# A change to a kernel

A Trainium2 kernel in Tile for eight cores. Each change is traced through the code before it is run; then its result is given, and at the end why.

## The inputs

From the reference program:

~~~python
kernel_name = 'mk_hybrid_d1_jaxref_r8_67dea5'
~~~

The reference program's inputs, by name, type and shape, before any split over the cores:

~~~text
L0_attn_a_x: bfloat16 [8, 512, 128]
L0_attn_a_Wi: bfloat16 [128, 512]
L0_attn_a_bi: bfloat16 [512]
L0_attn_a_Wx: bfloat16 [256, 384]
L0_attn_a_bx: bfloat16 [384]
L0_attn_a_Wdt: bfloat16 [64, 256]
L0_attn_a_bdt: bfloat16 [256]
L0_attn_a_A_log: bfloat16 [256, 64]
L0_attn_a_Dp: bfloat16 [256]
L0_attn_a_Wo: bfloat16 [256, 128]
L0_attn_a_bo: bfloat16 [128]
L0_attn_a_gamma: bfloat16 [128]
L0_attn_a_beta: bfloat16 [128]
L0_attn_b_Lambda_re: bfloat16 [64]
L0_attn_b_Lambda_im: bfloat16 [64]
L0_attn_b_B: bfloat16 [64, 128, 2]
L0_attn_b_C: bfloat16 [128, 64, 2]
L0_attn_b_D: bfloat16 [128]
L0_attn_b_log_step: bfloat16 [64, 1]
L0_ffn_Wg: bfloat16 [128, 8]
L0_ffn_W1: bfloat16 [8, 128, 256]
L0_ffn_W2: bfloat16 [8, 128, 256]
L0_ffn_W3: bfloat16 [8, 256, 128]
~~~

## The kernel

This version passes the check below. Parts that the changes do not touch are left out, as marked.

~~~python
import math
import concourse.bass as bass
import concourse.tile as tile
from concourse import mybir
BF = mybir.dt.bfloat16
FP16 = mybir.dt.float16
F32 = mybir.dt.float32
ALU = mybir.AluOpType
# ... lines 9 to 15 stand in the diff
def input_shard_spec():
    return {"L0_attn_a_x": (("core_a", "core_b", "hbm"), None, None)}
def kernel(tc, ins, outs):
    nc = tc.nc
    V, S, P, T, SY = nc.vector, nc.scalar, nc.gpsimd, nc.tensor, nc.sync
    g = {k[3:]: v for k, v in ins.items()}
    out = outs[0]
    from contextlib import ExitStack
    with ExitStack() as es, nc.allow_non_contiguous_dma(reason="small parameter loads"):
# ... lines 25 to 210 stand in the diff
        wg = ct([128, NE], BF, "wg")
        bsb = ct([128, 2 * D], BF, "bsb")
        csb = ct([128, 2 * NS], BF, "csb")
# ... lines 214 to 287 stand in the diff
            V.memset(COS[:, 0:1], 1.0)
            V.memset(SIN[:, 0:1], 0.0)
            cc = ct([128, 10, 2], F32, "s5_cc")
            V.tensor_copy(out=cc[:, 0, :], in_=cs[:])
            ln_ = 1
            for k in range(9):
                ck, sk = cc[:, k, 0:1], cc[:, k, 1:2]
                n_ = ln_
                t1 = wk.tile([128, 256], F32, name="s5t")
                V.tensor_scalar(out=t1[:, :n_], in0=SIN[:, :n_], scalar1=sk, scalar2=None, op0=ALU.mult)
                V.scalar_tensor_tensor(out=COS[:, n_:2 * n_], in0=COS[:, :n_], scalar=ck, in1=t1[:, :n_], op0=ALU.mult, op1=ALU.subtract)
                t2 = wk.tile([128, 256], F32, name="s5t")
                V.tensor_scalar(out=t2[:, :n_], in0=COS[:, :n_], scalar1=sk, scalar2=None, op0=ALU.mult)
                V.scalar_tensor_tensor(out=SIN[:, n_:2 * n_], in0=SIN[:, :n_], scalar=ck, in1=t2[:, :n_], op0=ALU.mult, op1=ALU.add)
                t3 = wk.tile([128, 1], F32, name="s5s")
                V.tensor_tensor(out=t3[:], in0=sk, in1=sk, op=ALU.mult)
                V.scalar_tensor_tensor(out=cc[:, k + 1, 0:1], in0=ck, scalar=ck, in1=t3[:], op0=ALU.mult, op1=ALU.subtract)
                V.scalar_tensor_tensor(out=cc[:, k + 1, 1:2], in0=ck, scalar=2.0, in1=sk, op0=ALU.mult, op1=ALU.mult)
                ln_ *= 2
            fre, fim, nr, ni, den, t_ = sm("fre"), sm("fim"), sm("nr"), sm("ni"), sm("den"), sm("t_")
            lim = sm("lim")
            V.tensor_copy(out=lim[:], in_=lp[:, 1:2])
            V.tensor_scalar(out=nr[:], in0=cs[:, 0:1], scalar1=rho[:], scalar2=-1.0, op0=ALU.mult, op1=ALU.add)
            V.tensor_tensor(out=ni[:], in0=cs[:, 1:2], in1=rho[:], op=ALU.mult)
            V.tensor_tensor(out=den[:], in0=lre[:], in1=lre[:], op=ALU.mult)
            V.scalar_tensor_tensor(out=den[:], in0=lim[:], scalar=lim[:], in1=den[:], op0=ALU.mult, op1=ALU.add)
            V.reciprocal(out=den[:], in_=den[:])
            V.tensor_tensor(out=t_[:], in0=ni[:], in1=lim[:], op=ALU.mult)
            V.scalar_tensor_tensor(out=fre[:], in0=nr[:], scalar=lre[:], in1=t_[:], op0=ALU.mult, op1=ALU.add)
            V.tensor_tensor(out=fre[:], in0=fre[:], in1=den[:], op=ALU.mult)
            V.tensor_tensor(out=t_[:], in0=nr[:], in1=lim[:], op=ALU.mult)
            V.scalar_tensor_tensor(out=fim[:], in0=ni[:], scalar=lre[:], in1=t_[:], op0=ALU.mult, op1=ALU.subtract)
            V.tensor_tensor(out=fim[:], in0=fim[:], in1=den[:], op=ALU.mult)
            co = ct([128, 4], F32, "s5_co")
            for ps_, cols in ((slice(0, 64), (fre, (fim, -1.0), fim, fre)), (slice(64, 128), (fim, fre, (fre, -1.0), fim))):
                for j, it in enumerate(cols):
                    if isinstance(it, tuple):
                        V.tensor_scalar(out=co[ps_, j:j + 1], in0=it[0][ps_, :], scalar1=it[1], scalar2=None, op0=ALU.mult)
                    else:
                        V.tensor_copy(out=co[ps_, j:j + 1], in_=it[ps_, :])
            b3 = bsb[:].rearrange("p (h r) -> p h r", r=2)
            bbT = ct([128, 2, 128], F32, "bbT")
            psbb = mm_ps([128, 2, 128])
            for j in range(2):
                t1 = wk.tile([128, D], F32, name="s5b")
                bb = wk.tile([128, D], F32, name="s5bb")
                V.tensor_scalar(out=t1[:], in0=b3[:, :, 0], scalar1=co[:, 2 * j:2 * j + 1], scalar2=None, op0=ALU.mult)
                V.scalar_tensor_tensor(out=bb[:], in0=b3[:, :, 1], scalar=co[:, 2 * j + 1:2 * j + 2], in1=t1[:], op0=ALU.mult, op1=ALU.add)
                T.transpose(psbb[:, j, :], bb[:], identf[:])
            V.tensor_copy(out=bbT[:], in_=psbb[:])
            c3 = csb[:].rearrange("h (p r) -> h p r", r=2)
            c2 = ct([128, 2, 2, NS], F32, "c2")
            V.tensor_copy(out=c2[:, 0, 0, :], in_=c3[:, :, 0])
            V.tensor_scalar(out=c2[:, 0, 1, :], in0=c3[:, :, 1], scalar1=-1.0, scalar2=None, op0=ALU.mult)
            V.tensor_copy(out=c2[:, 1, 0, :], in_=c2[:, 0, 1, :])
            V.tensor_scalar(out=c2[:, 1, 1, :], in0=c3[:, :, 0], scalar1=-1.0, scalar2=None, op0=ALU.mult)
            ccT = ct([128, 2, 128], F32, "ccT")
            pscc = mm_ps([128, 2, 128])
            for j in range(2):
                T.transpose(pscc[:, j, :], c2[:, j].rearrange("p a n -> p (a n)"), identf[:])
            V.tensor_copy(out=ccT[:], in_=pscc[:])
            dgD = ct([128, 128], F32, "dgD")
            V.tensor_scalar(out=dgD[:], in0=identf[:], scalar1=dvec[:], scalar2=None, op0=ALU.mult)
            rho_t = ct([128, CT], F32, "rho_t")
            V.memset(rho_t[:], 1.0)
            V.tensor_scalar(out=rho_t[:], in0=rho_t[:], scalar1=rho[:], scalar2=None, op0=ALU.mult)
            return COS, SIN, bbT, ccT, dgD, rho_t
        def bstats(x_in):
            st = wk.tile([128, 6], F32, name="ln_st1")
            mv = xp.tile([128, 2], F32, name="ln_mv1")
            V.bn_stats(out=st[:], in_=x_in)
            V.bn_aggr(out=mv[:], in_=st[:])
            return mv
        def rstd(mv):
            lv = wk.tile([128, 1], F32, name="ln_lv1")
            rs = xp.tile([128, 1], F32, name="ln_rs1")
            S.activation(out=lv[:], in_=mv[:, 1:2], func=ACT.Ln, bias=eps[:])
            S.activation(out=rs[:], in_=lv[:], func=ACT.Exp, scale=-0.5)
            return rs
# ... lines 367 to 373 stand in the diff
            T.matmul(pz[:], onesf[:], borf[:], start=True, stop=False)
            for h in range(2):
                T.matmul(pz[:], yT[:, h, :], wof[:, h, :], start=False, stop=(h == 1))
            z = xp.tile([128, D], F32, name="z")
            V.tensor_tensor(out=z[:], in0=pz[:], in1=xn[:, c, :], op=ALU.add)
            X[c, "z"], X[c, "zmv"] = z, bstats(z[:])
        def st_x1(c):
            z, mv = X[c, "z"], X[c, "zmv"]
            rs = rstd(mv)
            zn = wk.tile([128, D], F32, name="zn")
            V.tensor_scalar(out=zn[:], in0=z[:], scalar1=mv[:, 0:1], scalar2=rs[:], op0=ALU.subtract, op1=ALU.mult)
            V.tensor_tensor(out=zn[:], in0=zn[:], in1=gam[:], op=ALU.mult)
            x1 = xp.tile([128, D], F32, name="x1")
            V.tensor_tensor(out=x1[:], in0=zn[:], in1=xb[:, c, :], op=ALU.add)
            X[c, 1], X[c, "mv1"] = x1, bstats(x1[:])
        def st_gate(c, k):
            x_in, mv = X[c, k], X[c, f"mv{k}"]
            rs = rstd(mv)
            xf = wk.tile([128, D], F32, name="xf")
            V.tensor_scalar(out=xf[:], in0=x_in[:], scalar1=mv[:, 0:1], scalar2=rs[:], op0=ALU.subtract, op1=ALU.mult)
            pst = mm_ps([128, 128])
            T.transpose(pst[:], xf[:], identf[:])
            xh = xp.tile([128, 128], FP16, name="xh")
            xl = xp.tile([128, 128], FP16, name="xl")
            V.tensor_copy(out=xh[:], in_=pst[:])
            V.tensor_tensor(out=xl[:], in0=pst[:], in1=xh[:], op=ALU.subtract)
            psl = mm_ps([128, NE])
            T.matmul(psl[:], xh[:], wg[:], start=True, stop=False)
            T.matmul(psl[:], xl[:], wg[:], start=False, stop=True)
            lg = xp.tile([128, NE], F32, name="lg")
            V.tensor_copy(out=lg[:], in_=psl[:])
            m8 = xp.tile([128, 8], F32, name="m8")
            V.max(out=m8[:], in_=lg[:])
            nm = xp.tile([128, 1], F32, name="nm")
            V.tensor_scalar(out=nm[:], in0=m8[:, 0:1], scalar1=-1.0, scalar2=None, op0=ALU.mult)
            X[c, k, "f"] = (xh, xl, lg, m8, nm)
        def st_w(c, k):
            xh, xl, lg, m8, nm = X[c, k, "f"]
            ex = wk.tile([128, NE], F32, name="ex")
            S.activation(out=ex[:], in_=lg[:], func=ACT.Exp, bias=nm[:])
            em = wk.tile([128, NE], F32, name="em")
            V.scalar_tensor_tensor(out=em[:], in0=lg[:], scalar=m8[:, 1:2], in1=ex[:], op0=ALU.is_ge, op1=ALU.mult)
            sm_ = wk.tile([128, 1], F32, name="smx")
            V.reduce_sum(out=sm_[:], in_=em[:], axis=mybir.AxisListType.X)
            V.reciprocal(out=sm_[:], in_=sm_[:])
            wv = xp.tile([128, NE], F32, name="wv")
            V.tensor_scalar(out=wv[:], in0=em[:], scalar1=sm_[:], scalar2=None, op0=ALU.mult)
            X[c, k, "w"] = wv
        def st_hid(c, k):
# ... lines 423 to 451 left out
            if k == 1:
                x2 = xp.tile([128, D], F32, name="x2")
                V.tensor_tensor(out=x2[:], in0=pso[:], in1=X[c, 1][:], op=ALU.add)
                X[c, 2], X[c, "mv2"] = x2, bstats(x2[:])
            else:
                V.tensor_tensor(out=outc[:, c, :], in0=pso[:], in1=X[c, 3][:], op=ALU.add)
        def st_s5(c):
            COS, SIN, bbT, ccT, dgD, rho_t = X["s5"]
            x2, mv = X[c, 2], X[c, "mv2"]
            rs = rstd(mv)
            un = wk.tile([128, D], F32, name="un")
            V.tensor_scalar(out=un[:], in0=x2[:], scalar1=mv[:, 0:1], scalar2=rs[:], op0=ALU.subtract, op1=ALU.mult)
            pst = mm_ps([128, 128])
            T.transpose(pst[:], un[:], identf[:])
            unT = wk.tile([128, 128], F32, name="unT")
            V.tensor_copy(out=unT[:], in_=pst[:])
            psv = mm_ps([128, 2, CT])
            for j in range(2):
                T.matmul(psv[:, j, :], bbT[:, j, :], unT[:], start=True, stop=True)
            v1 = wk.tile([128, CT], F32, name="v1")
            v2 = wk.tile([128, CT], F32, name="v2")
            tsl = slice(c * CT, (c + 1) * CT)
            V.tensor_tensor(out=v1[:], in0=psv[:, 0, :], in1=COS[:, tsl], op=ALU.mult)
            V.tensor_tensor(out=v2[:], in0=psv[:, 1, :], in1=SIN[:, tsl], op=ALU.mult)
            V.tensor_tensor(out=v1[:], in0=v1[:], in1=v2[:], op=ALU.add)
            zz = wk.tile([128, CT], F32, name="zz")
            V.tensor_tensor_scan(out=zz[:], data0=rho_t[:], data1=v1[:],
                                 initial=(0.0 if c == 0 else X["zz"][:, CT - 1:CT]), op0=ALU.mult, op1=ALU.add)
            X["zz"] = zz
            zc = wk.tile([128, 2, CT], F32, name="zc")
            P.tensor_tensor(out=zc[:, 0, :], in0=zz[:], in1=COS[:, tsl], op=ALU.mult)
            V.tensor_tensor(out=zc[:, 1, :], in0=zz[:], in1=SIN[:, tsl], op=ALU.mult)
            psy = mm_ps([128, D])
            T.matmul(psy[:], unT[:], dgD[:], start=True, stop=False)
            for j in range(2):
                T.matmul(psy[:], zc[:, j, :], ccT[:, j, :], start=False, stop=(j == 1))
            x3 = xp.tile([128, D], F32, name="x3")
            V.tensor_tensor(out=x3[:], in0=psy[:], in1=x2[:], op=ALU.add)
            X[c, 3], X[c, "mv3"] = x3, bstats(x3[:])
        sched = {}
        def at(pos, *fns):
            sched.setdefault(pos, []).extend(fns)
        def silu_batch(items):
            def f():
                for c, k in items:
# ... lines 497 to 544 stand in the diff
            for f in sched[pos]:
                f()
        wes.close()
        fin = es.enter_context(tc.tile_pool(name="fin", bufs=1, reuse_waits="tile"))
        every = fin.tile([128, 8, NCH * D], BF, name="every")
        mine = outc[:].rearrange("p c d -> p (c d)")
        with tc.collective(replica_groups=[list(range(8))], shared_outs=[every[:]], sems=1) as ccx:
            (recv,) = ccx.sems
            ccx.remote_dma_broadcast_einops(every[:], mine, remote_sem=recv, repeat="R p f -> S p R f")
            ccx.wait_inc(recv, 16, acquire=[every[:]])
        for r in range(8):
            (SY, S)[r % 2].dma_start(out=out[r].rearrange("(c p) d -> p c d", p=128),
                                     in_=every[:, r, :].rearrange("p (c d) -> p c d", d=D))
~~~

## The check

Each version is built for the chip and then run in the instruction-level simulator with its race detector on. The run must end, and the outputs must be finite and agree with the reference within bounds. A version can fail by a data race, a semaphore race, a deadlock, NaN or inf, wrong values, a read of memory that it has not written, or a refusal by the build. The simulator fills memory that was never written with NaN and refuses most reads of bytes that still belong to an earlier tile. Tile gives a tile its slot at its first write; tiles of one tag take their slots in the order in which the code first writes them, while other ready work may be reordered; a deadlock over slots is found when the kernel is built.

## Change 1, to the kernel above

~~~diff
--- before.py
+++ after.py
@@ -9,7 +9,8 @@
 ACT = mybir.ActivationFunctionType
 L, D, DI, NS = 512, 128, 256, 64
 NCH, CT = 4, 128
-NQ = 16
+CHUNKS = ((0, 256), (256, 128), (384, 128))
+UE = 2048
 NE, HID = 8, 256
 TWO_PI = 2.0 * math.pi
 MAGIC = 12582912.0
@@ -25,186 +26,29 @@
         cst = es.enter_context(tc.tile_pool(name="cst", bufs=1))
         big = es.enter_context(tc.tile_pool(name="big", bufs=2))
         dr = es.enter_context(tc.tile_pool(name="dr", bufs=1, space=bass.MemoryType.DRAM))
-        psE = es.enter_context(tc.tile_pool(name="psE", bufs=3, space=bass.MemoryType.PSUM))
         psY = es.enter_context(tc.tile_pool(name="psY", bufs=2, space=bass.MemoryType.PSUM))
-        psM = es.enter_context(tc.tile_pool(name="psM", bufs=3, space=bass.MemoryType.PSUM))
+        psM = es.enter_context(tc.tile_pool(name="psM", bufs=6, space=bass.MemoryType.PSUM))
         def ct(shape, dt, name):
             return cst.tile(shape, dt, name=name)
         def mm_ps(shape=None, dt=F32):
             return psM.tile(shape or [128, 512], dt, name="psm")
         x_sb = ct([128, NCH, D], BF, "x_sb")
-        SY.dma_start(out=x_sb[:], in_=g["attn_a_x"][0].rearrange("(c p) d -> p c d", p=128))
-        alog2 = ct([128, 4, NS], BF, "alog2")
-        for half in range(2):
-            S.dma_start(out=alog2[64 * half:64 * half + 64], in_=g["attn_a_A_log"][:, :].rearrange("(b p) n -> p b n", p=64))
+        xr = g["attn_a_x"][0].rearrange("(c p) d -> p c d", p=128)
+        wi = ct([128, 4 * 128], BF, "wi")
+        wx = ct([128, 2, 384], BF, "wx")
+        wdt = ct([64, DI], BF, "wdt")
+        bi = ct([128, 4], BF, "bi")
+        bx = ct([128, 3], BF, "bx")
+        bxB = ct([64, 1], BF, "bxB")
+        bdt = ct([128, 2], BF, "bdt")
+        dp = ct([128, 2], BF, "dp")
         alog = ct([128, 2, NS], BF, "alog")
-        S.dma_start(out=alog[:], in_=g["attn_a_A_log"][:, :].rearrange("(h p) n -> p h n", p=128))
-        wi = ct([128, 4 * 128], BF, "wi")
-        SY.dma_start(out=wi[:], in_=g["attn_a_Wi"][:, :])
-        wx = ct([128, 2, 384], BF, "wx")
-        SY.dma_start(out=wx[:], in_=g["attn_a_Wx"][:, :].rearrange("(k p) n -> p k n", p=128))
-        wdt = ct([64, DI], BF, "wdt")
-        SY.dma_start(out=wdt[:], in_=g["attn_a_Wdt"][:, :])
-        wdt2 = ct([64, 4, 2, 64], BF, "wdt2")
-        V.tensor_copy(out=wdt2[:], in_=wdt[:].rearrange("p (b m) -> p b m", b=4).unsqueeze(2).broadcast_to([64, 4, 2, 64]))
-        def vec(name, src, k):
-            t = ct([128, k], BF, name)
-            P.dma_start(out=t[:], in_=src[:].rearrange("(k p) -> p k", p=128))
-            return t
-        bi = vec("bi", g["attn_a_bi"], 4)
-        bx = vec("bx", g["attn_a_bx"], 3)
-        bdt = vec("bdt", g["attn_a_bdt"], 2)
-        bdt2 = ct([128, 4], BF, "bdt2")
-        for half in range(2):
-            P.dma_start(out=bdt2[64 * half:64 * half + 64, :], in_=g["attn_a_bdt"][:].rearrange("(b p) -> p b", p=64))
-        dp = vec("dp", g["attn_a_Dp"], 2)
         lp = ct([128, 3], BF, "lp")
-        for half in range(2):
-            ps_ = slice(64 * half, 64 * half + 64)
-            S.dma_start(out=lp[ps_, 0:1], in_=g["attn_b_Lambda_re"][:].unsqueeze(1))
-            S.dma_start(out=lp[ps_, 1:2], in_=g["attn_b_Lambda_im"][:].unsqueeze(1))
-            S.dma_start(out=lp[ps_, 2:3], in_=g["attn_b_log_step"][:, :])
         wo = ct([128, 2, D], BF, "wo")
-        SY.dma_start(out=wo[:], in_=g["attn_a_Wo"][:, :].rearrange("(k p) n -> p k n", p=128))
         borow = ct([1, D], BF, "borow")
-        P.dma_start(out=borow[:], in_=g["attn_a_bo"][:].unsqueeze(0))
         gam = ct([128, D], BF, "gam")
-        P.dma_start(out=gam[:], in_=g["attn_a_gamma"][:].unsqueeze(0).broadcast_to([128, D]))
         bet = ct([128, D], BF, "bet")
-        P.dma_start(out=bet[:], in_=g["attn_a_beta"][:].unsqueeze(0).broadcast_to([128, D]))
         dvec = ct([128, 1], BF, "dvec")
-        P.dma_start(out=dvec[:], in_=g["attn_b_D"][:].unsqueeze(1))
-        ident = ct([128, 128], FP16, "ident")
-        identf = ct([128, 128], F32, "identf")
-        ident2 = ct([128, 64], FP16, "ident2")
-        ones_f = ct([128, 128], BF, "ones_f")
-        V.memset(ones_f[:], 1.0)
-        for t_, in_ in ((identf, ones_f[:]), (ident, ones_f[:])):
-            P.affine_select(out=t_[:], in_=in_, pattern=[[-1, 128]], base=0, channel_multiplier=1,
-                            compare_op=ALU.is_equal, fill=0.0)
-        V.tensor_tensor(out=ident2[:], in0=ident[:, 0:64], in1=ident[:, 64:128], op=ALU.add)
-        eps = ct([128, 1], F32, "eps")
-        V.memset(eps[:], 1e-5)
-        man = es.enter_context(tc.manual_schedule(engines={mybir.EngineType.Activation}))
-        def tabs(name):
-            S.preload_act_table_set(name)
-        LNEXP = "natural_log_exp_and_others"
-        tabs(LNEXP)
-        a_f = ct([128, 2, NS], F32, "a_f")
-        a_2 = ct([128, 4, NS], F32, "a_2")
-        a_hi = ct([128, 4, NS], FP16, "a_hi")
-        a_s = ct([128, 4, NS], F32, "a_s")
-        S.activation(out=a_2[:], in_=alog2[:], func=ACT.Exp)
-        S.activation(out=a_f[:], in_=alog[:], func=ACT.Exp)
-        V.tensor_scalar(out=a_2[:], in0=a_2[:], scalar1=-1.0, scalar2=-60000.0, op0=ALU.mult, op1=ALU.max)
-        V.tensor_scalar(out=a_f[:], in0=a_f[:], scalar1=-1.0, scalar2=-60000.0, op0=ALU.mult, op1=ALU.max)
-        V.tensor_copy(out=a_hi[:], in_=a_2[:])
-        V.tensor_copy(out=a_s[0:64], in_=a_hi[0:64])
-        V.tensor_tensor(out=a_s[64:128], in0=a_2[64:128], in1=a_hi[64:128], op=ALU.subtract)
-        dgA = ct([128, 4, NS, 64], FP16, "dgA")
-        def sm(name, w=1):
-            return ct([128, w], F32, "s5_" + name)
-        lre, step, th, rho = sm("lre"), sm("step"), sm("th"), sm("rho")
-        V.tensor_scalar(out=lre[:], in0=lp[:, 0:1], scalar1=-1e-4, scalar2=None, op0=ALU.min)
-        S.activation(out=step[:], in_=lp[:, 2:3], func=ACT.Exp)
-        S.activation(out=rho[:], in_=lre[:], func=ACT.Exp, scale=step[:])
-        V.tensor_tensor(out=th[:], in0=lp[:, 1:2], in1=step[:], op=ALU.mult)
-        cs = sm("cs", 2)
-        rrs = []
-        for j, off in ((0, 0.25), (1, 0.0)):
-            kk, rr = sm(f"kk{j}"), sm(f"rr{j}")
-            rrs.append(rr)
-            V.tensor_scalar(out=kk[:], in0=th[:], scalar1=1.0 / TWO_PI, scalar2=off, op0=ALU.mult, op1=ALU.add)
-            V.tensor_scalar(out=kk[:], in0=kk[:], scalar1=MAGIC, scalar2=None, op0=ALU.add)
-            V.tensor_scalar(out=kk[:], in0=kk[:], scalar1=-MAGIC, scalar2=None, op0=ALU.add)
-            V.tensor_scalar(out=rr[:], in0=th[:], scalar1=off * TWO_PI, scalar2=None, op0=ALU.add)
-            V.scalar_tensor_tensor(out=rr[:], in0=kk[:], scalar=-TWO_PI, in1=rr[:], op0=ALU.mult, op1=ALU.add)
-            V.tensor_scalar(out=rr[:], in0=rr[:], scalar1=3.1415925, scalar2=-3.1415925, op0=ALU.min, op1=ALU.max)
-        pro_es = ExitStack()
-        pro = pro_es.enter_context(tc.tile_pool(name="pro", bufs=1))
-        def pt(shape, dt, name):
-            return pro.tile(shape, dt, name=name)
-        xn = ct([128, NCH, D], F32, "xn")
-        xb = ct([128, NCH, D], F32, "xb")
-        st = pt([128, NCH, 6], F32, "st")
-        mv = pt([128, NCH, 2], F32, "mv")
-        lv = pt([128, NCH], F32, "lv")
-        rs = pt([128, NCH], F32, "rs")
-        for c in range(NCH):
-            V.bn_stats(out=st[:, c, :], in_=x_sb[:, c, :])
-            V.bn_aggr(out=mv[:, c, :], in_=st[:, c, :])
-        S.activation(out=lv[:], in_=mv[:, :, 1], func=ACT.Ln, bias=eps[:])
-        S.activation(out=rs[:], in_=lv[:], func=ACT.Exp, scale=-0.5)
-        xnh = pt([128, L], FP16, "xnh")
-        xnl = pt([128, L], FP16, "xnl")
-        psT = mm_ps()
-        for c in range(NCH):
-            V.tensor_scalar(out=xn[:, c, :], in0=x_sb[:, c, :], scalar1=mv[:, c, 0:1], scalar2=rs[:, c:c + 1],
-                            op0=ALU.subtract, op1=ALU.mult)
-            T.transpose(psT[:, c * 128:(c + 1) * 128], xn[:, c, :], identf[:])
-        S.activation(out=xnh[:], in_=psT[:], func=ACT.Copy)
-        V.tensor_tensor(out=xnl[:], in0=psT[:], in1=xnh[:], op=ALU.subtract)
-        xs = pt([128, 2, L], F32, "xs")
-        xsh = pt([128, 2, L], FP16, "xsh")
-        xsl = pt([128, 2, L], FP16, "xsl")
-        sres = pt([128, 2, L], F32, "sres")
-        for blk in range(4):
-            ps = mm_ps()
-            T.matmul(ps[:], wi[:, blk * 128:(blk + 1) * 128], xnh[:], start=True, stop=False)
-            T.matmul(ps[:], wi[:, blk * 128:(blk + 1) * 128], xnl[:], start=False, stop=True)
-            if blk < 2:
-                S.activation(out=xs[:, blk, :], in_=ps[:], func=ACT.Silu, bias=bi[:, blk:blk + 1])
-                V.tensor_copy(out=xsh[:, blk, :], in_=xs[:, blk, :])
-                V.tensor_tensor(out=xsl[:, blk, :], in0=xs[:, blk, :], in1=xsh[:, blk, :], op=ALU.subtract)
-            else:
-                S.activation(out=sres[:, blk - 2, :], in_=ps[:], func=ACT.Silu, bias=bi[:, blk:blk + 1])
-        for j in range(2):
-            S.activation(out=cs[:, j:j + 1], in_=rrs[j][:], func=ACT.Sin)
-        tabs("softplus")
-        def xdbl(lo, hi):
-            ps = mm_ps()
-            i = 0
-            for t_ in (xsh, xsl):
-                for k in range(2):
-                    T.matmul(ps[:hi - lo], wx[:, k, lo:hi], t_[:, k, :], start=(i == 0), stop=(i == 3))
-                    i += 1
-            return ps
-        ps = xdbl(0, 128)
-        dB = pt([64, L], FP16, "dB")
-        V.tensor_scalar(out=dB[:], in0=ps[0:64, :], scalar1=bx[0:64, 0:1], scalar2=None, op0=ALU.add)
-        Bf = pt([128, L], F32, "Bf")
-        S.activation(out=Bf[64:128], in_=ps[64:128, :], func=ACT.Identity, bias=bx[64:128, 0:1])
-        bdram = dr.tile([NS, NCH, CT], F32, name="bdram")
-        SY.dma_start(out=bdram[:], in_=Bf[64:128].rearrange("p (c t) -> p c t", c=NCH))
-        delta = pt([128, 2, L], F32, "delta")
-        dd = ct([128, 4, L], FP16, "dd")
-        for b in range(4):
-            ps = mm_ps()
-            T.matmul(ps[:], wdt2[:, b].rearrange("p r m -> p (r m)"), dB[:], start=True, stop=True)
-            S.activation(out=dd[:, b, :], in_=ps[:], func=ACT.Softplus, bias=bdt2[:, b:b + 1])
-        for h in range(2):
-            ps = mm_ps()
-            T.matmul(ps[:], wdt[:, h * 128:(h + 1) * 128], dB[:], start=True, stop=True)
-            S.activation(out=delta[:, h, :], in_=ps[:], func=ACT.Softplus, bias=bdt[:, h:h + 1])
-        tabs(LNEXP)
-        u = ct([128, 2, L], F32, "u")
-        V.tensor_tensor(out=u[:], in0=delta[:], in1=xs[:], op=ALU.mult)
-        a0 = ct([128, NCH - 1, 2, NS], F32, "a0")
-        cf = pt([128, 2, L], F32, "cf")
-        g1 = ct([128, 2, L], F32, "g1")
-        g2 = ct([128, 2, L], F32, "g2")
-        def late_prologue():
-            for h in range(2):
-                ps = xdbl(128 + 128 * h, 256 + 128 * h)
-                S.activation(out=cf[:, h, :], in_=ps[:], func=ACT.Identity, bias=bx[:, 1 + h:2 + h])
-            for c in range(1, NCH):
-                for h in range(2):
-                    S.activation(out=a0[:, c - 1, h, :], in_=a_f[:, h, :], func=ACT.Exp, scale=delta[:, h, c * CT:c * CT + 1])
-            V.tensor_tensor(out=g1[:], in0=cf[:], in1=sres[:], op=ALU.mult)
-            for h in range(2):
-                V.scalar_tensor_tensor(out=g2[:, h, :], in0=xs[:, h, :], scalar=dp[:, h:h + 1], in1=sres[:, h, :],
-                                       op0=ALU.mult, op1=ALU.mult)
-            V.tensor_tensor(out=xb[:], in0=x_sb[:], in1=bet[:].unsqueeze(1).broadcast_to([128, NCH, D]), op=ALU.add)
         w1 = ct([128, NE, HID], BF, "w1")
         w2 = ct([128, NE, HID], BF, "w2")
         w3 = ct([128, NE, 2, D], BF, "w3")
@@ -214,74 +58,247 @@
         wof = ct([128, 2, D], F32, "wof")
         borf = ct([1, D], F32, "borf")
         onesf = ct([1, 128], F32, "onesf")
+        def colvec(eng, t, src):
+            eng.dma_start(out=t[:], in_=src[:].rearrange("(k p) -> p k", p=128))
+        SY.dma_start(out=x_sb[:, 0:2, :], in_=xr[:, 0:2, :])
+        S.dma_start(out=wi[:], in_=g["attn_a_Wi"][:, :])
+        S.dma_start(out=wx[:], in_=g["attn_a_Wx"][:, :].rearrange("(k p) n -> p k n", p=128))
+        colvec(SY, bi, g["attn_a_bi"])
+        SY.dma_start(out=wdt[:], in_=g["attn_a_Wdt"][:, :])
+        colvec(SY, bx, g["attn_a_bx"])
+        colvec(SY, bdt, g["attn_a_bdt"])
+        SY.dma_start(out=bxB[:], in_=g["attn_a_bx"][64:128].unsqueeze(1))
+        SY.dma_start(out=x_sb[:, 2:4, :], in_=xr[:, 2:4, :])
+        ident = ct([128, 128], FP16, "ident")
+        identf = ct([128, 128], F32, "identf")
+        ones_f = ct([128, 128], BF, "ones_f")
+        V.memset(ones_f[:], 1.0)
+        P.affine_select(out=identf[:], in_=ones_f[:], pattern=[[-1, 128]], base=0, channel_multiplier=1,
+                        compare_op=ALU.is_equal, fill=0.0)
+        P.dma_start(out=alog[:], in_=g["attn_a_A_log"][:, :].rearrange("(h p) n -> p h n", p=128))
+        colvec(P, dp, g["attn_a_Dp"])
+        V.tensor_copy(out=ident[:], in_=identf[:])
+        eps = ct([128, 1], F32, "eps")
+        V.memset(eps[:], 1e-5)
+        man = es.enter_context(tc.manual_schedule(engines={mybir.EngineType.Activation}))
+        def tabs(name):
+            S.preload_act_table_set(name)
+        LNEXP = "natural_log_exp_and_others"
+        tabs(LNEXP)
+        def sm(name, w=1):
+            return ct([128, w], F32, "s5_" + name)
+        a_f = ct([128, 2, NS], F32, "a_f")
+        lre, step, th, rho = sm("lre"), sm("step"), sm("th"), sm("rho")
+        cs = sm("cs", 2)
+        rrs = [sm("rr0"), sm("rr1")]
+        def a_prep():
+            S.activation(out=a_f[:], in_=alog[:], func=ACT.Exp)
+            V.tensor_scalar(out=a_f[:], in0=a_f[:], scalar1=-1.0, scalar2=-60000.0, op0=ALU.mult, op1=ALU.max)
+        pro_es = ExitStack()
+        pro = pro_es.enter_context(tc.tile_pool(name="pro", bufs=1))
+        def pt(shape, dt, name):
+            return pro.tile(shape, dt, name=name)
+        xn = ct([128, NCH, D], F32, "xn")
+        xb = ct([128, NCH, D], F32, "xb")
+        delta = ct([128, 2, L], F32, "delta")
+        u = ct([128, 2, L], F32, "u")
+        a0 = ct([128, 2, 2, NS], F32, "a0")
+        g1 = ct([128, 2, L], F32, "g1")
+        g2 = ct([128, 2, L], F32, "g2")
+        st = pt([128, NCH, 6], F32, "st")
+        mv = pt([128, NCH, 2], F32, "mv")
+        lv = pt([128, NCH], F32, "lv")
+        rs = pt([128, NCH], F32, "rs")
+        xnh = pt([128, L], FP16, "xnh")
+        xnl = pt([128, L], FP16, "xnl")
+        xs = pt([128, 2, L], F32, "xs")
+        xsh = pt([128, 2, L], FP16, "xsh")
+        xsl = pt([128, 2, L], FP16, "xsl")
+        sres = pt([128, 2, L], F32, "sres")
+        cf = pt([128, 2, L], F32, "cf")
+        dB = pt([64, L], FP16, "dB")
+        Bf = pt([64, L], F32, "Bf")
+        bdram = dr.tile([NS, L], F32, name="bdram")
+        def p_norm(c0, n):
+            for c in range(c0, c0 + n):
+                V.bn_stats(out=st[:, c, :], in_=x_sb[:, c, :])
+                V.bn_aggr(out=mv[:, c, :], in_=st[:, c, :])
+            sl = slice(c0, c0 + n)
+            S.activation(out=lv[:, sl], in_=mv[:, sl, 1], func=ACT.Ln, bias=eps[:])
+            S.activation(out=rs[:, sl], in_=lv[:, sl], func=ACT.Exp, scale=-0.5)
+            psT = mm_ps([128, 128 * n])
+            for c in range(c0, c0 + n):
+                V.tensor_scalar(out=xn[:, c, :], in0=x_sb[:, c, :], scalar1=mv[:, c, 0:1], scalar2=rs[:, c:c + 1],
+                                op0=ALU.subtract, op1=ALU.mult)
+                T.transpose(psT[:, (c - c0) * 128:(c - c0 + 1) * 128], xn[:, c, :], identf[:])
+            ts = slice(c0 * 128, (c0 + n) * 128)
+            S.activation(out=xnh[:, ts], in_=psT[:], func=ACT.Copy)
+            V.tensor_tensor(out=xnl[:, ts], in0=psT[:], in1=xnh[:, ts], op=ALU.subtract)
+        def p_inproj(blk, t0, n):
+            ps = mm_ps([128, n])
+            T.matmul(ps[:], wi[:, blk * 128:(blk + 1) * 128], xnh[:, t0:t0 + n], start=True, stop=False)
+            T.matmul(ps[:], wi[:, blk * 128:(blk + 1) * 128], xnl[:, t0:t0 + n], start=False, stop=True)
+            return ps
+        def p_xs(t0, n):
+            ts = slice(t0, t0 + n)
+            pss = [p_inproj(blk, t0, n) for blk in range(2)]
+            for blk in range(2):
+                S.activation(out=xs[:, blk, ts], in_=pss[blk][:], func=ACT.Silu, bias=bi[:, blk:blk + 1])
+            for blk in range(2):
+                V.tensor_copy(out=xsh[:, blk, ts], in_=xs[:, blk, ts])
+                V.tensor_tensor(out=xsl[:, blk, ts], in0=xs[:, blk, ts], in1=xsh[:, blk, ts], op=ALU.subtract)
+        def p_sres():
+            for blk in range(2):
+                ps = p_inproj(2 + blk, 0, L)
+                S.activation(out=sres[:, blk, :], in_=ps[:], func=ACT.Silu, bias=bi[:, 2 + blk:3 + blk])
+        def xdbl(lo, hi, t0, n):
+            ps = mm_ps([128, n])
+            i = 0
+            for t_ in (xsh, xsl):
+                for k in range(2):
+                    T.matmul(ps[:hi - lo], wx[:, k, lo:hi], t_[:, k, t0:t0 + n], start=(i == 0), stop=(i == 3))
+                    i += 1
+            return ps
+        def p_delta(t0, n):
+            ts = slice(t0, t0 + n)
+            psd = xdbl(0, 64, t0, n)
+            psb = xdbl(64, 128, t0, n)
+            V.tensor_scalar(out=dB[:, ts], in0=psd[0:64, :], scalar1=bx[0:64, 0:1], scalar2=None, op0=ALU.add)
+            S.activation(out=Bf[:, ts], in_=psb[0:64, :], func=ACT.Identity, bias=bxB[:])
+            for h in range(2):
+                ps = mm_ps([128, n])
+                T.matmul(ps[:], wdt[:, h * 128:(h + 1) * 128], dB[:, ts], start=True, stop=True)
+                S.activation(out=delta[:, h, ts], in_=ps[:], func=ACT.Softplus, bias=bdt[:, h:h + 1])
+                V.tensor_tensor(out=u[:, h, ts], in0=delta[:, h, ts], in1=xs[:, h, ts], op=ALU.mult)
+            SY.dma_start(out=bdram[:, ts], in_=Bf[:, ts])
+        def late_prologue():
+            for h in range(2):
+                ps = xdbl(128 + 128 * h, 256 + 128 * h, 0, L)
+                S.activation(out=cf[:, h, :], in_=ps[:], func=ACT.Identity, bias=bx[:, 1 + h:2 + h])
+            for i in range(2):
+                t = CHUNKS[i + 1][0]
+                for h in range(2):
+                    S.activation(out=a0[:, i, h, :], in_=a_f[:, h, :], func=ACT.Exp, scale=delta[:, h, t:t + 1])
+            V.tensor_tensor(out=g1[:], in0=cf[:], in1=sres[:], op=ALU.mult)
+            for h in range(2):
+                V.scalar_tensor_tensor(out=g2[:, h, :], in0=xs[:, h, :], scalar=dp[:, h:h + 1], in1=sres[:, h, :],
+                                       op0=ALU.mult, op1=ALU.mult)
+            V.tensor_tensor(out=xb[:], in0=x_sb[:], in1=bet[:].unsqueeze(1).broadcast_to([128, NCH, D]), op=ALU.add)
         def late_loads():
+            P.dma_start(out=borow[:], in_=g["attn_a_bo"][:].unsqueeze(0))
+            P.dma_start(out=gam[:], in_=g["attn_a_gamma"][:].unsqueeze(0).broadcast_to([128, D]))
+            P.dma_start(out=bet[:], in_=g["attn_a_beta"][:].unsqueeze(0).broadcast_to([128, D]))
+            P.dma_start(out=dvec[:], in_=g["attn_b_D"][:].unsqueeze(1))
+            P.dma_start(out=wo[:], in_=g["attn_a_Wo"][:, :].rearrange("(k p) n -> p k n", p=128))
+            for half in range(2):
+                ps_ = slice(64 * half, 64 * half + 64)
+                SY.dma_start(out=lp[ps_, 0:1], in_=g["attn_b_Lambda_re"][:].unsqueeze(1))
+                SY.dma_start(out=lp[ps_, 1:2], in_=g["attn_b_Lambda_im"][:].unsqueeze(1))
+                SY.dma_start(out=lp[ps_, 2:3], in_=g["attn_b_log_step"][:, :])
+                SY.dma_start(out=bsb[ps_, :], in_=g["attn_b_B"][:, :, :].rearrange("p h r -> p (h r)"))
+            SY.dma_start(out=csb[:], in_=g["attn_b_C"][:, :, :].rearrange("h p r -> h (p r)"))
             SY.dma_start(out=wg[:], in_=g["ffn_Wg"][:, :])
-            for half in range(2):
-                SY.dma_start(out=bsb[64 * half:64 * half + 64, :], in_=g["attn_b_B"][:, :, :].rearrange("p h r -> p (h r)"))
-            SY.dma_start(out=csb[:], in_=g["attn_b_C"][:, :, :].rearrange("h p r -> h (p r)"))
             SY.dma_start(out=w1[:], in_=g["ffn_W1"][:, :, :].rearrange("e c h -> c e h"))
             SY.dma_start(out=w2[:], in_=g["ffn_W2"][:, :, :].rearrange("e c h -> c e h"))
             SY.dma_start(out=w3[:], in_=g["ffn_W3"][:, :, :].rearrange("e (b p) c -> p e b c", p=128))
+        def late_small():
             P.tensor_copy(out=wof[:], in_=wo[:])
             P.tensor_copy(out=borf[:], in_=borow[:])
             P.memset(onesf[:], 1.0)
-        NQU = NCH * 8
+            V.tensor_scalar(out=lre[:], in0=lp[:, 0:1], scalar1=-1e-4, scalar2=None, op0=ALU.min)
+            S.activation(out=step[:], in_=lp[:, 2:3], func=ACT.Exp)
+            S.activation(out=rho[:], in_=lre[:], func=ACT.Exp, scale=step[:])
+            V.tensor_tensor(out=th[:], in0=lp[:, 1:2], in1=step[:], op=ALU.mult)
+            for j, off in ((0, 0.25), (1, 0.0)):
+                kk, rr = sm(f"kk{j}"), rrs[j]
+                V.tensor_scalar(out=kk[:], in0=th[:], scalar1=1.0 / TWO_PI, scalar2=off, op0=ALU.mult, op1=ALU.add)
+                V.tensor_scalar(out=kk[:], in0=kk[:], scalar1=MAGIC, scalar2=None, op0=ALU.add)
+                V.tensor_scalar(out=kk[:], in0=kk[:], scalar1=-MAGIC, scalar2=None, op0=ALU.add)
+                V.tensor_scalar(out=rr[:], in0=th[:], scalar1=off * TWO_PI, scalar2=None, op0=ALU.add)
+                V.scalar_tensor_tensor(out=rr[:], in0=kk[:], scalar=-TWO_PI, in1=rr[:], op0=ALU.mult, op1=ALU.add)
+                V.tensor_scalar(out=rr[:], in0=rr[:], scalar1=3.1415925, scalar2=-3.1415925, op0=ALU.min, op1=ALU.max)
+        def second_half():
+            p_norm(2, 2)
+            tabs("silu_and_others")
+            p_xs(256, 256)
+            p_sres()
+            for j in range(2):
+                S.activation(out=cs[:, j:j + 1], in_=rrs[j][:], func=ACT.Sin)
+            tabs("softplus")
+            p_delta(256, 256)
+            tabs(LNEXP)
         outc = ct([128, NCH, D], BF, "outc")
         cy = ct([128, 2, NS], F32, "cy")
-        AAs = [ct([128, NQ, CT], F32, f"AA{i}") for i in range(3)]
+        AAs = [ct([128, UE], F32, f"AA{i}") for i in range(3)]
         for a_ in AAs:
-            P.memset(a_[:, :, 0:1], 0.0)
+            P.memset(a_[:].rearrange("p (n t) -> p n t", t=256)[:, :, 0:1], 0.0)
         live, ubs, bosd, yTd, ypd, X = {}, {}, {}, {}, {}, {}
-        def dec(qi):
-            return qi // 8, qi % 2, (qi % 8) // 2
-        def dgA_build(b, q, eng):
-            if eng is V:
-                for n in range(q * NQ, (q + 1) * NQ):
-                    V.tensor_scalar(out=dgA[:, b, n, :], in0=ident2[:], scalar1=a_s[:, b, n:n + 1], scalar2=None, op0=ALU.mult)
+        units = []
+        for ci, (t0, n_) in enumerate(CHUNKS):
+            nq = UE // n_
+            for q in range(NS // nq):
+                for h in range(2):
+                    units.append((ci, t0, n_, nq, q * nq, h))
+        NU = len(units)
+        first_of = {}
+        for i, x_ in enumerate(units):
+            first_of.setdefault(x_[0], i)
+        def v3(t, n_):
+            return t[:].rearrange("p (n t) -> p n t", t=n_)
+        def bos_load(qi):
+            ci, t0, n_, nq, n0, h = units[qi]
+            t = big.tile([128, UE], F32, name="bos")
+            SY.dma_start(out=v3(t, n_), in_=bdram[n0:n0 + nq, t0:t0 + n_].unsqueeze(0).broadcast_to([128, nq, n_]))
+            bosd[ci, n0] = t
+        def exps(qi):
+            ci, t0, n_, nq, n0, h = units[qi]
+            AA = AAs[qi % 3]
+            if ci == 1 and qi - first_of[1] < 3:
+                P.memset(v3(AA, n_)[:, :, 0:1], 0.0)
+            for j in range(nq):
+                S.activation(out=v3(AA, n_)[:, j, 1:n_], in_=delta[:, h, t0 + 1:t0 + n_], func=ACT.Exp, scale=a_f[:, h, n0 + j:n0 + j + 1])
+            live[qi] = AA
+        bps = []
+        def bcast_first():
+            for j in range(4):
+                ps = mm_ps([128, 2, 256])
+                for m in range(2):
+                    n = 2 * j + m
+                    T.matmul(ps[:, m, :], identf[0:64, n:n + 1].broadcast_to([64, 128]), Bf[:, 0:256], start=True, stop=True)
+                bps.append(ps)
+        def ubm(qi):
+            ci, t0, n_, nq, n0, h = units[qi]
+            ub = big.tile([128, UE], F32, name="ub")
+            uu = u[:, h, t0:t0 + n_].unsqueeze(1)
+            if qi < 2:
+                for j in range(4):
+                    V.tensor_tensor(out=v3(ub, n_)[:, 2 * j:2 * j + 2, :], in0=bps[j][:], in1=uu.broadcast_to([128, 2, n_]), op=ALU.mult)
             else:
-                P.tensor_tensor(out=dgA[:, b, q * NQ:(q + 1) * NQ, :], in0=ident2[:].unsqueeze(1).broadcast_to([128, NQ, 64]),
-                                in1=a_s[:, b, q * NQ:(q + 1) * NQ].unsqueeze(2).broadcast_to([128, NQ, 64]), op=ALU.mult)
-        def bos_load(c, q):
-            t = big.tile([128, NQ, CT], F32, name="bos")
-            SY.dma_start(out=t[:], in_=bdram[q * NQ:(q + 1) * NQ, c, :].unsqueeze(0).broadcast_to([128, NQ, CT]))
-            bosd[c, q] = t
-        def exps(qi):
-            c, h, q = dec(qi)
-            AA = AAs[qi % 3]
-            tsl = slice(c * CT, (c + 1) * CT)
-            for j in range(4):
-                pe = psE.tile([128, 4, CT], F32, name="pe")
-                for m in range(4):
-                    n = q * NQ + 4 * j + m
-                    for s_ in range(2):
-                        T.matmul(pe[64 * s_:64 * s_ + 64, m, :], dgA[:, 2 * h + s_, n, :], dd[:, 2 * h + s_, tsl], start=True, stop=True)
-                S.activation(out=AA[:, 4 * j:4 * j + 4, 1:CT], in_=pe[:, :, 1:CT], func=ACT.Exp)
-            live[qi] = AA
-        def ubm(qi):
-            c, h, q = dec(qi)
-            n0 = q * NQ
-            ub = big.tile([128, NQ, CT], F32, name="ub")
-            eng = V if qi == 0 else P
-            eng.tensor_tensor(out=ub[:], in0=bosd[c, q][:],
-                              in1=u[:, h, c * CT:(c + 1) * CT].unsqueeze(1).broadcast_to([128, NQ, CT]), op=ALU.mult)
-            if c > 0:
-                P.tensor_tensor(out=ub[:, :, 0], in0=ub[:, :, 0], in1=cy[:, h, n0:n0 + NQ], op=ALU.add)
+                P.tensor_tensor(out=v3(ub, n_), in0=v3(bosd[ci, n0], n_), in1=uu.broadcast_to([128, nq, n_]), op=ALU.mult)
+            if ci > 0:
+                P.tensor_tensor(out=v3(ub, n_)[:, :, 0], in0=v3(ub, n_)[:, :, 0], in1=cy[:, h, n0:n0 + nq], op=ALU.add)
             ubs[qi] = ub
         def core(qi):
-            c, h, q = dec(qi)
-            n0 = q * NQ
+            ci, t0, n_, nq, n0, h = units[qi]
             AA = live.pop(qi)
             ub = ubs.pop(qi)
-            if qi % 8 == 0:
-                ypd[c] = psY.tile([128, 2, CT], F32, name="yp")
-            ypt = ypd[c]
-            hh = big.tile([128, NQ, CT], F32, name="hh")
-            V.tensor_tensor_scan(out=hh[:].rearrange("p n k -> p (n k)"), data0=AA[:].rearrange("p n k -> p (n k)"),
-                                 data1=ub[:].rearrange("p n k -> p (n k)"), initial=0.0, op0=ALU.mult, op1=ALU.add)
-            if c < NCH - 1:
-                P.tensor_tensor(out=cy[:, h, n0:n0 + NQ], in0=hh[:, :, CT - 1], in1=a0[:, c, h, n0:n0 + NQ], op=ALU.mult)
-            for n in range(NQ):
-                T.matmul(ypt[:, h, :], identf[:], hh[:, n, :], start=(qi % 8 == 0 and n == 0), stop=(qi % 8 == 7 and n == NQ - 1))
+            first = first_of[ci] == qi
+            last = qi + 1 == NU or units[qi + 1][0] != ci
+            if first:
+                yp = psY.tile([128, 2, 256], F32, name="yp")
+                for k in range(n_ // 128):
+                    ypd[t0 // 128 + k] = (yp, 128 * k)
+            ypt = ypd[t0 // 128][0]
+            hh = big.tile([128, UE], F32, name="hh")
+            parts = 2 if qi == 0 else 1
+            w = UE // parts
+            for i in range(parts):
+                sl = slice(i * w, (i + 1) * w)
+                V.tensor_tensor_scan(out=hh[:, sl], data0=AA[:, sl], data1=ub[:, sl], initial=0.0, op0=ALU.mult, op1=ALU.add)
+            if ci < 2:
+                P.tensor_tensor(out=cy[:, h, n0:n0 + nq], in0=v3(hh, n_)[:, :, n_ - 1], in1=a0[:, ci, h, n0:n0 + nq], op=ALU.mult)
+            for n in range(nq):
+                T.matmul(ypt[:, h, 0:n_], identf[:], v3(hh, n_)[:, n, :], start=(first and n == 0), stop=(last and n == nq - 1))
         def s5_consts():
             COS = ct([128, L], F32, "COS")
             SIN = ct([128, L], F32, "SIN")
@@ -367,7 +384,7 @@
         def st_z(c):
             tsl = slice(c * CT, (c + 1) * CT)
             y1 = wk.tile([128, 2, CT], F32, name="y1")
-            V.tensor_tensor(out=y1[:], in0=ypd[c][:], in1=g1[:, :, tsl], op=ALU.mult)
+            V.tensor_tensor(out=y1[:], in0=ypd[c][0][:, :, ypd[c][1]:ypd[c][1] + 128], in1=g1[:, :, tsl], op=ALU.mult)
             yT = wk.tile([128, 2, CT], F32, name="yT")
             V.tensor_tensor(out=yT[:], in0=y1[:], in1=g2[:, :, tsl], op=ALU.add)
             pz = mm_ps([128, D])
@@ -497,48 +514,56 @@
                     st_hid(c, k)
                 tabs(LNEXP)
             return f
-        for c in range(NCH):
-            b = 8 * (c + 1)
-            at(b + 0, lambda c=c: st_z(c))
-            at(b + 1, lambda c=c: st_x1(c))
-            at(b + 2, lambda c=c: st_gate(c, 1))
-            at(b + 3, lambda c=c: st_w(c, 1))
-            at(b + 4, silu_batch([(c, 1)] + ([(c - 1, 3)] if c > 0 else [])))
-            at(b + 6, lambda c=c: st_s5(c))
-            at(b + 7, lambda c=c: st_gate(c, 3))
-            at(b + 8, lambda c=c: st_w(c, 3))
-        at(8 * NCH + 11, lambda: st_hid(NCH - 1, 3))
+        for c, p in ((0, 16), (1, 16), (2, 24), (3, 32)):
+            at(p, lambda c=c: st_z(c))
+            at(p + 1, lambda c=c: st_x1(c))
+            at(p + 2, lambda c=c: st_gate(c, 1))
+            at(p + 2, lambda c=c: st_w(c, 1))
+        at(19, silu_batch([(0, 1), (1, 1)]))
+        at(21, lambda: st_s5(0), lambda: st_s5(1))
+        at(22, lambda: st_gate(0, 3), lambda: st_gate(1, 3))
+        at(23, lambda: st_w(0, 3), lambda: st_w(1, 3))
+        at(27, silu_batch([(0, 3), (1, 3), (2, 1)]))
+        at(29, lambda: st_s5(2))
+        at(30, lambda: st_gate(2, 3))
+        at(31, lambda: st_w(2, 3))
+        at(35, silu_batch([(3, 1), (2, 3)]))
+        at(36, lambda: st_s5(3), lambda: st_gate(3, 3), lambda: st_w(3, 3), lambda: st_hid(3, 3))
         LA = 2
-        for q in range(2):
-            bos_load(0, q)
-        dgA_build(0, 0, V)
-        dgA_build(1, 0, V)
-        dgA_build(2, 0, P)
-        dgA_build(3, 0, P)
+        p_norm(0, 2)
+        a_prep()
+        tabs("silu_and_others")
+        p_xs(0, 256)
+        tabs("softplus")
+        p_delta(0, 256)
+        tabs(LNEXP)
+        bcast_first()
+        exps(0)
         ubm(0)
-        exps(0)
+        late_loads()
         exps(1)
-        late_loads()
-        late_prologue()
-        pro_es.close()
-        wes = ExitStack()
-        wk = wes.enter_context(tc.tile_pool(name="wk", bufs=2, reuse_waits="tile"))
-        xp = wes.enter_context(tc.tile_pool(name="xp", bufs=3, reuse_waits="tile"))
-        for qi in range(NQU):
-            c, h, q = dec(qi)
-            if qi % 2 == 0 and qi < 6:
-                for b in range(4):
-                    dgA_build(b, q + 1, V)
-            if qi + LA < NQU:
+        ubm(1)
+        bos_load(2)
+        for qi in range(NU):
+            if qi == 2:
+                late_small()
+                second_half()
+            if qi == 4:
+                late_prologue()
+            if qi == 6:
+                pro_es.close()
+                wes = ExitStack()
+                wk = wes.enter_context(tc.tile_pool(name="wk", bufs=2, reuse_waits="tile"))
+                xp = wes.enter_context(tc.tile_pool(name="xp", bufs=3, reuse_waits="tile"))
+            if qi == 8:
+                X["s5"] = s5_consts()
+            if qi + LA < NU:
                 exps(qi + LA)
-            if qi + 1 < NQU:
+            if 2 <= qi + 1 < NU:
                 ubm(qi + 1)
-            if qi % 2 == 0 and qi + 4 < NQU:
-                c2_, _, q2_ = dec(qi + 4)
-                bos_load(c2_, q2_)
+            if qi % 2 == 0 and qi + 4 < NU:
+                bos_load(qi + 4)
             core(qi)
-            if qi == 5:
-                X["s5"] = s5_consts()
             for f in sched.pop(qi, []):
                 f()
         for pos in sorted(sched):
~~~

### Trace

1. Diff in order.
 - Constants: `NQ` goes; `CHUNKS` = (0,256), (256,128), (384,128) and `UE = 2048` come.
 - Pools: `psE` (3 banks) is dropped and `psM` goes from 3 to 6 buffers.
 - Loads: reordered, with `bxB` new; `alog2`, `wdt2`, `bdt2`, `dgA`, `dd`, `ident2` go.
 - Prologue: cut into `p_norm`, `p_xs`, `p_sres`, `p_delta`, `late_prologue`, `late_small`, `second_half`. `a0` becomes [128,2,2,NS], and `bdram` becomes [NS, L].
 - Units: a `units` table, flat `AAs`, `bcast_first`, and new `exps`, `ubm`, `core`.
 - `st_z` reads `ypd[c]` as a pair.
 - The schedule positions and the main loop are rewritten, with prologue parts moved inside the loop.

2. PSUM banks. `yp` is [128,2,256] F32, 2048 bytes, one bank; two buffers give 2, and `psM` at 6 gives 8 in all. The largest `psM` tile is 512 F32, one bank. The total is exactly 8 and fits.

3. Unit table. Chunk 0: nq = 2048/256 = 8, 8 groups × 2 halves = units 0..15. Chunk 1: nq = 16, 4 × 2 = units 16..23. Chunk 2: units 24..31. NU = 32, so the positions 16, 24, 32 lie after the last core of each chunk. The third `yp` is first written at unit 24, after `st_z(0)` and `st_z(1)` at position 16 have read the first. No slot cycle shows.

4. SBUF. 16·128 = 8·256 = 2048 F32, so the `big` tiles and `AAs` keep 8 KiB each. `dgA` (32768 bytes) and `dd` (4096) leave, while `delta` (4096) moves into `cst`. Space shrinks.

5. Does `AA` hold a zero at the head of each segment? The initial memset covers multiples of 256. For chunk 1, `if ci == 1 and qi - first_of[1] < 3` hits units 16, 17, 18, which are buffers 1, 2, 0, so all three gain zeros at multiples of 128. At trip 14 `exps(16)` takes buffer 1, last read by `core(13)`, already issued; Tile orders the write after that read. Unit 0's two scan parts split at 1024, a multiple of 256, where `AA` is 0, so `initial=0.0` is harmless.

6. `bcast_first`. The stationary operand is column n of `identf[0:64]` repeated over 128 columns; the product with `Bf[:, 0:256]` puts row n of `Bf` on all partitions. n = 2j+m runs 0..7, which serves units 0 and 1 (n0 = 0, both halves). Two `start=True` matmuls share a bank: the PSUM page of the Trainium skill says the flag clears bits, not data, and nothing accumulates here, so the first half survives. Four of the six `psM` slots are held until `ubm(1)`, and nothing issued between takes a `psM` tile.

7. `bosd`. `bos_load(2)` precedes the loop; trip 0 loads unit 4, trip 2 loads unit 6. `ubm(2)` at trip 1 reads `bosd[0, 8]`, present. Odd units share n0 with the even unit before them. `bdram[:, 0:256]` was written in `p_delta(0, 256)`. Chunk 1's load comes at trip 12, after `second_half` at trip 2 wrote columns 256..511. Closed.

8. `yp` accumulation. Only the very first matmul of a chunk has `start`, on half 0; half 1's columns find clear bits and overwrite. The two halves use disjoint columns of the bank, the arrangement that the PSUM page of the Trainium skill allows.

9. The carry. `core` has `if ci < 2:` then `P.tensor_tensor(out=cy[:, h, n0:n0 + nq], in0=v3(hh, n_)[:, :, n_ - 1], in1=a0[:, ci, h, n0:n0 + nq], ...)`. For qi = 0: ci = 0, h = 0, n0 = 0, so it reads `a0[:, 0, 0, 0:8]`. Who has written those bytes by then? The only writer of `a0` is in `late_prologue`: `S.activation(out=a0[:, i, h, :], in_=a_f[:, h, :], func=ACT.Exp, scale=delta[:, h, t:t + 1])`.

10. Where is `late_prologue` called? Before the loop the order is `p_norm(0, 2)`, `a_prep`, `p_xs`, `p_delta(0, 256)`, `bcast_first`, `exps(0)`, `ubm(0)`, `late_loads`, `exps(1)`, `ubm(1)`, `bos_load(2)`. None writes `a0`. In the loop stands `if qi == 4: late_prologue()`. So trips 0, 1, 2 and 3 issue `core(0)`..`core(3)` first, reading `a0[:, 0, 0:2, 0:16]` before any instruction in program order writes it. In the version before, `late_prologue()` came ahead of the whole loop.

11. Could Tile turn the order round? It tracks dependencies in the order of the code: a read traced before the write gives the write a wait on the read, not the reverse. Moreover the values need `delta[:, h, 256]`, produced by `second_half()` at qi == 2, after `core(0)` and `core(1)`. So at `core(0)` the operand's inputs do not exist either. The tile has no slot yet, since its first write is still to come. The read is of memory never written, or of a tile with no storage at all.

12. Consequence if it ran: units 0..3 would give NaN `cy` for states 0..15 of both halves, and `ubm(16)`, `ubm(17)` would add it into chunk 1. The read itself comes first.

13. Remaining order. For `cy` in chunk 1, `ubm(16)` at trip 15 reads h = 0, n 0..15, produced by cores 0 and 2, and `core(16)` overwrites later. `rrs` is written in `late_small` ahead of `second_half`'s Sin. `lp`, `wo`, `bet` are loaded in `late_loads` before use. `bxB` is loaded before `p_delta`. `pro_es.close()` at trip 6 follows `late_prologue` at trip 4, and `wk` exists by `s5_consts` at trip 8. No second fault appears.

14. Weighing. One fault is certain on every schedule: `a0` is read by the Pool multiply in `core(0)` four trips before its first write. It should be reported as a read of unwritten memory, at tracing or in the simulator; NaN would be its later effect, and a build complaint about a tile with no writer is the next possibility. The forecast is failure by G.

Verdict before the run: it reads memory that it has not written, or goes out of bounds (chance of passing: 4 in 100).

### Result

The version read memory that it had not written, or went out of bounds.

~~~text
concourse.bass_interp.WorkerFailure: Worker process crashed during simulation: 1 (exit code 1), 2 (exit code 1), 3 (exit code 1), 4 (exit code 1), 5 (exit code 1), 6 (exit code 1), 7 (exit code 1), 8 (exit code 1)
Worker 1 raised RuntimeError: Attempt to read data for sbuf tensor a0_170 (id: 47) accessed memory that's uninitialized
(The other workers' errors are in this exception's `raised`, and on stderr.)
~~~

## Trying a fix

Steps 9 to 11 name it: the uninitialized `a0_170` in the message is `a0`, read by `core(0)` before `late_prologue`. The factor needs `delta` column 256, so the cure keeps the raw state in `cy` and multiplies by `a0` in `ubm`, at chunk 1 and 2.

~~~diff
--- before.py
+++ after.py
@@ -277,4 +277,5 @@
                 P.tensor_tensor(out=v3(ub, n_), in0=v3(bosd[ci, n0], n_), in1=uu.broadcast_to([128, nq, n_]), op=ALU.mult)
             if ci > 0:
+                P.tensor_tensor(out=cy[:, h, n0:n0 + nq], in0=cy[:, h, n0:n0 + nq], in1=a0[:, ci - 1, h, n0:n0 + nq], op=ALU.mult)
                 P.tensor_tensor(out=v3(ub, n_)[:, :, 0], in0=v3(ub, n_)[:, :, 0], in1=cy[:, h, n0:n0 + nq], op=ALU.add)
             ubs[qi] = ub
@@ -297,5 +298,5 @@
                 V.tensor_tensor_scan(out=hh[:, sl], data0=AA[:, sl], data1=ub[:, sl], initial=0.0, op0=ALU.mult, op1=ALU.add)
             if ci < 2:
-                P.tensor_tensor(out=cy[:, h, n0:n0 + nq], in0=v3(hh, n_)[:, :, n_ - 1], in1=a0[:, ci, h, n0:n0 + nq], op=ALU.mult)
+                P.tensor_copy(out=cy[:, h, n0:n0 + nq], in_=v3(hh, n_)[:, :, n_ - 1])
             for n in range(nq):
                 T.matmul(ypt[:, h, 0:n_], identf[:], v3(hh, n_)[:, n, :], start=(first and n == 0), stop=(last and n == nq - 1))
~~~

`a0` is now first read by `ubm(16)` at trip 15, after its writes at trip 4. Each `cy` element is multiplied once per later chunk, before that chunk's `core` overwrites it, and index `ci - 1` matches the old factor. No tile is added. The remaining risk is a second fault that the early stop hid, in left-out lines. Chance of passing: 84 in 100.

The patched version passed the check.

The pass bears out the cause and step 13's finding of no second fault; the patched version was not run on a chip. The patch cures the fault, since no read of `a0` is left before trip 4. It adds one Pool multiply in `ubm` for each of units 16 to 31, while the Pool multiply in `core` for units 0 to 23 becomes a Pool copy. Another place to mend is the call order, with `late_small()`, which writes the `rrs` that `second_half()` reads, then `second_half()` and the `a0` writes before `core(0)`; this gives up their place inside the loop, and it was not run.

## Why change 1 failed

The rule comes from the code and the message: for most reads, as for this Pool multiply's, bytes must be written before they are read, and Tile keeps a dependency in code order, so a later write cannot be moved ahead of the read. Before the change, the call of `late_prologue()` ahead of the whole loop protected these lines.

Wrong values are to be expected on a chip too: the code multiplies carries of states 0 to 15 by whatever those bytes hold, and `ubm(16)` and `ubm(17)` add them into chunk 1 (not run).

The trace in hindsight. Steps 9 and 10 decided it, and both hold. The result settles what steps 11 and 14 left open: the program was built, and the read stopped the simulator at a named SBUF tensor, rather than the build refusing a tile without storage. Step 11's other possibility, a tile with no storage at all, was not borne out: the read reached an SBUF tensor that had storage and lacked only a write. Step 12's NaN carry was not run, since the read stopped first. The patched version passed, so step 13's order for the rest of the change held in the check.

To carry over. When prologue work is moved into a software-pipelined loop, find for each tile it writes the first trip that reads it, and compare that with the trip at which the moved call stands, and within one trip with the order of the calls; here `a0` was read in trip 0 and written in trip 4.
